# A change to a kernel

A Trainium2 kernel in raw Bass. Each change is traced through the code before it is run; then its result is given, and at the end why.

## The inputs

The reference program's inputs, by name, type and shape:

~~~text
x: float32 [1250, 512]
src: int32 [41250]
dst: int32 [41250]
edge_attr_8: float32 [41250, 8]
L0_gnn_ln_g: float32 [512]
L0_gnn_ln_b: float32 [512]
L0_gnn_Wq: float32 [512, 512]
L0_gnn_bq: float32 [512]
L0_gnn_Wk: float32 [512, 512]
L0_gnn_bk: float32 [512]
L0_gnn_Wv: float32 [512, 512]
L0_gnn_bv: float32 [512]
L0_gnn_W1: float32 [512, 512]
L0_gnn_b1: float32 [512]
L0_gnn_W2: float32 [512, 512]
L0_gnn_b2: float32 [512]
L0_mix_Wq: float32 [512, 512]
L0_mix_bq: float32 [512]
L0_mix_Wk: float32 [512, 512]
L0_mix_bk: float32 [512]
L0_mix_Wv: float32 [512, 512]
L0_mix_bv: float32 [512]
L0_mix_Wp: float32 [512, 512]
L0_mix_bp: float32 [512]
~~~

## The kernel

This version passes the check below. Parts that the changes do not touch are left out, as marked.

~~~python
import concourse.bass as bass
from concourse import mybir
from contextlib import ExitStack
F32 = mybir.dt.float32
BF16 = mybir.dt.bfloat16
I32 = mybir.dt.int32
U32 = mybir.dt.uint32
ALU = mybir.AluOpType
ACT = mybir.ActivationFunctionType
AX = mybir.AxisListType
N, D, H = 1250, 512, 8
HD = D // H
E = 41250
P = 128
NT = 10
NP = NT * P
LAST = N - (NT - 1) * P
KC = D // P
# ... lines 19 to 23 left out
QL = 125
CJ = 15
NCH = 22
# ... lines 27 to 34 left out
EMPTY = 1.2345678
# ... lines 36 to 45 left out
GT = E // QL
# ... lines 47 to 76 left out
        self.eng, self.sem, self.n = eng, sem, 0
# ... lines 78 to 80 left out
    def link(self, instruction):
        self.inc(instruction)
        self.eng.wait_ge(self.sem, self.n)
# ... lines 84 to 121 left out
def gps_layer(nc, x, src, dst, w_edge, ln_g, ln_b, Wq, bq, Wk, bk, Wv, bv, W1, b1, W2, b2,
              mWq, mbq, mWk, mbk, mWv, mbv, mWp, mbp, out):
    ctx = ExitStack()
    with ctx:
        ctx.enter_context(nc.allow_non_contiguous_dma(reason="columns of biases; rows of edges"))
        def sb(name, shape, dt=F32):
            return ctx.enter_context(nc.sbuf_tensor(name, shape, dt))
        def sem(name):
            return ctx.enter_context(nc.semaphore(name))
# ... lines 131 to 138 left out
        QT = sb("QT", [P, KC, NP])
        V = sb("V", [P, NT, D])
        QMN = sb("QMN", [P, KC * NP])
# ... lines 142 to 189 left out
        slot = [ar(2048 * i, 2048).rearrange("p (k n) -> p k n", k=KC) for i in range(4)]
        xnT = ar(8192, 5120).rearrange("p (k n) -> p k n", k=KC)
        x2T = [ar(13312 + 2048 * i, 2048).rearrange("p (k n) -> p k n", k=KC) for i in range(2)]
        ta = ar(17408, 2048).rearrange("p (t d) -> p t d", t=4)
        stg = [ar(19520 + 512 * i, 512) for i in range(2)]
        crow = ar(19520, P, 6 * KC)
        folds = [ar(19520 + 512 * i, 512) for i in range(2)]
        ball = ar(20488, 512)
        KM = [ar(13312 + 512 * i, 512) for i in range(2)]
        VM = [ar((14336, 19456)[i], 520).rearrange("p (h c) -> p h c", h=H) for i in range(2)]
        zK = ar(19976, 512)
        eK = ar(20488, 512)
        eQ = [ar(17408 + 1024 * i, 512) for i in range(2)]
        rQ = [ar(17920 + 1024 * i, 512) for i in range(2)]
        KVW = ar(8192, 2048).rearrange("p (k n) -> p k n", k=KC)
        W1T = ar(10240, 2048).rearrange("p (k n) -> p k n", k=KC)
        sWq, sWk, sWv, sMq = slot
        sMk, sMv, sMp, sW1 = slot[0], slot[1], slot[2], slot[3]
        sW2 = ar(14856, 2048).rearrange("p (k n) -> p k n", k=KC)
        W12 = slot[1]
        kvBD = ar(12288, 512).rearrange("p (k n) -> p k n", k=KC)
        kvT = ar(12800, 512).rearrange("p (k n) -> p k n", k=KC)
        ksE = ar(17408, KC * 32).rearrange("p (k h) -> p k h", k=KC)
        dT = ar(17952, NP)
        zN = ar(21032, NT * H).rearrange("p (t h) -> p t h", t=NT)
        zb = [ar(19520 + 512 * i, 512) for i in range(2)]
        iota_i = ar(20544, 330).bitcast(I32)
        steps1250 = ar(20874, 330)
        lists = ar(21204, 10 * SLOTS, QL).rearrange("p (i s) -> p i s", s=SLOTS)
        QM = QMN[:, :].rearrange("p (k n) -> p k n", k=KC)
        num = QMN[:, :].rearrange("p (t d) -> p t d", t=NT)
        key = QMN[0:QL, 0:NCH * WIN].rearrange("p (k w) -> p k w", w=WIN)
        r2B = QMN[:, 1760:3040]
        same = QMN[0:QL, 3040:3520].bitcast(BF16).rearrange("p (j h) -> p j h", j=CJ)
        loser = QMN[0:QL, 3520:3850].rearrange("p (k j) -> p k j", k=NCH)
        e1 = QMN[0:QL, 4000:4330]
        e2 = QMN[0:QL, 4330:4660]
        zeq = QMN[0:QL, 4330:4660].rearrange("p (k j) -> p k j", k=NCH)
        cell = QMN[0:QL, 4660:4990].rearrange("p (k j) -> p k j", k=NCH)
        oneslot = QMN[0:QL, 0:SLOTS * X].rearrange("p (s x) -> p s x", s=SLOTS)
        oc1 = QMN[0:QL, 4000:4160].rearrange("p (c s) -> p c s", c=NT)
        cum = QMN[0:QL, 4160:4320].rearrange("p (c s) -> p c s", c=NT)
        slm = QMN[0:QL, 4320:4480].rearrange("p (c s) -> p c s", c=NT)
        dmx = QMN[0:QL, 4480:4640].rearrange("p (c s) -> p c s", c=NT)
        tot = QMN[0:QL, 3040:3050]
        adj = QMN[0:QL, 3056:3066]
        sW = V[0:QL, 0:4, :].rearrange("p t d -> p (t d)")[:, 0:NCH * WIN].bitcast(I32).rearrange("p (k w) -> p k w", w=WIN)
        dW = V[0:QL, 4:8, :].rearrange("p t d -> p (t d)")[:, 0:NCH * WIN].bitcast(I32).rearrange("p (k w) -> p k w", w=WIN)
        dwin = KT[0:QL, 0:2, :].rearrange("p k n -> p (k n)")[:, 0:NCH * WIN].rearrange("p (k w) -> p k w", w=WIN)
        dtmp = QMN[0:QL, 4000:4330].rearrange("p (k j) -> p k j", k=NCH)
        wchk = V[0:QL, 0:6, :].rearrange("p t d -> p (t d)")[:, 0:330 * H].rearrange("p (t h) -> p t h", h=H)
        wide = [ar(a, 512) for a in (0, 512, 1024, 1536, 20544, 21056, 19520, 20032)]
        payf = pay[:, :, :, :].rearrange("p r j h -> p (r j h)")
        narrow = [ar(384 * i, 384) for i in range(5)] + [payf[:, 512:896], wide[6], payf[:, 896:1280]]
        PT = [[[half[2 * i + hh] for hh in range(2)] for i in range(4)] for half in (wide, wide, narrow)]
        Wt = [ar(15392, 4096).rearrange("p (d h) -> p d h", h=H), ar(4096, 4096).rearrange("p (d h) -> p d h", h=H)]
        sets = [[ar(a + 512 * hh, 512) for hh in range(2)] for a in (8192, 9216)] + [[bias_row[1 + hh][:, :] for hh in range(2)]] + [[ar(12288 + 512 * hh, 512) for hh in range(2)]]
        tight = [[ar(8192 + 672 * i + 336 * hh, 336) for hh in range(2)] for i in range(3)]
        ws = [sets, sets, [tight[0], tight[1], sets[2], tight[2]]]
        KVx = [ar(10240 + 1024 * i, 1024) for i in range(3)]
        KTx = [ar(13312 + 440 * i, 440).rearrange("p (k n) -> p k n", k=KC) for i in range(2)]
        pen = [ar(14192 + 256 * i, 256).bitcast(BF16) for i in range(2)]
        tb = ar(14704, 512)
        fo = payf[:, 0:512]
        te = ar(20544, 512)
        te_last, tb_last = ar(15392, 512), ar(15904, 512)
        tm = ar(20032, 512)
        y51 = ar(20544, 408).rearrange("p (t c) -> p t c", t=8)
        hot = ar(20960, 384).rearrange("p (t c) -> p t c", t=8)
        dig = ar(21344, 96).rearrange("p (t c) -> p t c", t=8)
        di = ar(21440, 96).bitcast(I32).rearrange("p (t c) -> p t c", t=8)
        g_src = ar(8192, GT, QL).bitcast(I32)
        g_dst = ar(8522, GT, QL).bitcast(I32)
        g_w = ar(8852, GT * H, QL)
        g_q = ar(11492, 512)
        g_kv = ar(12004, 1024, QL)
        g_st = ar(13028, SW)
        g_r = ar(13556, D + H, QL)
        g_b = ar(14076, H * QL, QL).rearrange("p (h e) -> p h e", h=H)
        g_pen = ar(15076, QL, QL)
        g_eq = ar(15201, QL, QL)
        g_of, g_last = ar(15326, 1, QL), ar(15327, 1, QL)
        g_sc, g_ws, g_tm, g_mn = (ar(15328 + 8 * i, H, QL) for i in range(4))
        g_df, g_ex = (ar(15360 + 16 * i, 16, QL) for i in range(2))
        g_prod = ar(19520, 512)
        g_new = ar(20032, SW, QL)
        g_o, g_d, g_wi = (ar(20560 + i, 1, QL).bitcast(U32) for i in range(3))
        g_rec = ar(20563, H)
        g_init = ar(20571, SW)
        bank = [ctx.enter_context(nc.psum_tensor(f"bank{i}", [P, 512], F32)) for i in range(8)]
        s_const = sem("consts_ready")
        s_zt = sem("empty_tile_ready")
        s_pad = sem("pads_ready")
        s_edges = sem("edges_loaded")
        s_x = [sem(f"x_loaded{j}") for j in range(3)]
        s_xb = sem("x_loaded_first_half")
        s_xpad = sem("x_padded")
        s_col = sem("columns_loaded")
        s_colp = sem("columns_turned")
        s_cols = sem("columns_ready")
        s_row = sem("rows_loaded")
        s_w4 = [sem(f"weights_loaded{i}") for i in range(4)]
        s_mk_l, s_mv_l, s_mp_l, s_w1_l, s_w2_l, s_b2_l, s_mbp_l = (sem(n) for n in (
            "mk_loaded", "mv_loaded", "mp_loaded", "w1_loaded", "w2_loaded", "b2_loaded", "mbp_loaded"))
        s_empty = [sem(f"emptied{i}") for i in range(4)]
        s_pay = [sem(f"weights_of_edges{i}") for i in range(4)]
        s_idx = sem("cells_ready")
        s_sc = [sem(f"scattered{i}") for i in range(2)]
        s_lists = sem("losers_listed")
        s_wx = sem("loser_weights")
        s_xs = sem("losers_scattered")
        s_tot = sem("loser_totals")
        s_base = sem("loser_bases")
        s_hot = sem("loser_slots_ready")
        s_xdp = sem("loser_destinations")
        s_xd = sem("loser_index_ready")
        s_viol = sem("violations_ready")
        s_flagp = sem("violations_summed")
        s_flag = sem("flag_ready")
        s_chk = sem("weights_to_check_loaded")
        s_kvx = [sem(f"loser_rows_loaded{i}") for i in range(3)]
        s_d, s_a, s_p = sem("dve_chain"), sem("act_chain"), sem("pool_chain")
        s_mvr = sem("moments_ready")
        s_sq1 = sem("root1_ready")
        s_v2 = sem("var2_ready")
        s_sq2 = sem("root2_ready")
        s_r2 = sem("gain2_ready")
        s_r2p = sem("gain2_spread")
        s_r2b = sem("gain2_row_ready")
        s_xn = sem("normed")
        s_res = sem("residual_ready")
        s_tt = sem("transposed")
        s_ta = sem("transposes_taken")
        s_td = sem("inputs2_ready")
        s_pr = sem("projected")
        s_pf = [sem(f"projection_taken{i}") for i in range(4)]
        s_bp = sem("biases_folded")
        s_fq = sem("query_parts_copied")
        s_fk = sem("key_parts_copied")
        s_be = sem("biases_ready")
        s_krow = sem("k_rows_staged")
        s_kvst = [sem(f"kv_rows_stored{i}") for i in range(2)]
        s_vst = sem("v_rows_stored")
        s_mqn = sem("mix_q_min")
        s_mqe = sem("mix_q_parts")
        s_qm = sem("mix_q_ready")
        s_mkn = sem("mix_k_min")
        s_mke = sem("mix_k_exp")
        s_km = sem("mix_k_ready")
        s_kv = sem("mix_kv_summed")
        s_kve = sem("mix_kv_ready")
        s_z = sem("mix_z_ready")
        s_zb = sem("mix_z_copied")
        s_wl = [sem(f"tile_loaded{i}") for i in range(2)]
        s_laid = sem("mask_laid")
        s_pen = sem("mask_ready")
        s_s = [sem(f"scores_ready{i}") for i in range(4)]
        s_bk = [sem(f"bank_read{i}") for i in range(NB)]
        s_nm = sem("shift_ready")
        s_exp = sem("exp_ready")
        s_t = sem("probs_transposed")
        s_pv = sem("values_summed")
        s_vfa = sem("first_values_kept")
        s_vfd = sem("values_merged")
        s_df = sem("shift_change_ready")
        s_fo = sem("shift_factor_ready")
        s_r = sem("inverse_ready")
        s_fp = sem("factor_spread")
        s_rb = sem("inverse_copied")
        s_rp = sem("inverse_spread")
# ... lines 360 to 387 left out
        def view(ap, offset, dims):
            return bass.AP(tensor=ap.tensor, offset=offset, ap=[list(d) for d in dims])
        def scattered(eng, k):
            for i in range(2):
                n = (k + 1 - i) // 2
                if n > 0:
                    eng.wait_ge(s_sc[i], 16 * CJ * n)
        def taken(eng, what):
            r = PROJ_OF[what]
            eng.wait_ge(s_pf[r % 4], r // 4 + 1)
        def use(what):
            return bank[USE_OF[what] % NB][:, :]
        def read(what):
            return s_bk[USE_OF[what] % NB]
        def free(eng, what):
            r = USE_OF[what]
            if r >= NB:
                eng.wait_ge(s_bk[r % NB], r // NB)
        def gone(eng, what):
            r = USE_OF[what]
            eng.wait_ge(s_bk[r % NB], r // NB + 1)
        @block.sync
        def _(sp):
            tabz = w_tab.rearrange("(p r c) h -> p r (c h)", p=P, r=NT)
            wq = w_edge.rearrange("(k q j) h -> k q j h", k=NCH, q=QL)
            def load_edges():
                for a, to in ((src, sW), (dst, dW)):
                    sp.dma_start(to[:, 1:NCH, :], view(a, CE - HALO, ((CJ, QL), (CE, NCH - 1), (1, WIN)))).then_inc(s_edges, 16)
                    sp.dma_start(to[5:QL, 0, :], view(a, 5 * CJ - HALO, ((CJ, QL - 5), (1, WIN)))).then_inc(s_edges, 16)
                sp.wait_ge(s_pad, 2)
                for a, to in ((src, sW), (dst, dW)):
                    for q in range(5):
                        sp.dma_start(to[q:q + 1, 0, HALO - CJ * q:WIN], view(a, 0, ((1, 1), (1, CJ * (q + 1))))).then_inc(s_edges, 16)
            def empty(k):
                if k == 0:
                    sp.wait_ge(s_zt, 1)
                if k >= 4:
                    sp.wait_ge(s_empty[k % 4], emptied(k - 4))
                a = EDGE[k - 1] if k else 0
                n = (EDGE[k] - a) * H
                parts = PARTS[k]
                for i in range(parts):
                    b, m = a * H + n // parts * i, n // parts
                    sp.dma_start(tabz[:, :, b:b + m], ztile[:, 0:m].unsqueeze(1).to_broadcast([P, NT, m])).then_inc(s_empty[k % 4], 16)
            def load_weights_of_edges(k):
                if k > 4:
                    scattered(sp, max(k - RING + 1, (k - 3) * 5 // 8))
                sp.dma_start(pay[0:QL, k % RING, :, :], wq[k]).then_inc(s_pay[k % 4], 16)
            sp.dma_start(sWk, wv(Wk)).then_inc(s_w4[1], 16)
            load_edges()
            for k in range(3):
                load_weights_of_edges(k)
                empty(k)
            sp.wait_ge(s_idx, 1)
            sp.dma_start(wchk, w_edge.rearrange("(p t) h -> p t h", p=QL)).then_inc(s_chk, 16)
            load_weights_of_edges(3)
            empty(3)
            for k in range(4, NCH):
                sp.wait_ge(s_pay[k % 4], 16 * (k // 4))
                load_weights_of_edges(k)
                empty(k)
            tabw = w_tab.rearrange("(t p c) h -> t p (c h)", p=P, c=COLS)
            def load_tile(w):
                g, c = w // NT, w % NT
                d0, n = GROUPS[g]
                if c == 0:
                    scattered(sp, READY[g])
                    if g == 2:
                        sp.wait_ge(s_xs, 16 * SLOTS)
                if w == 0:
                    sp.wait_ge(s_pr, PROJ_OF["kvw", KC - 1] + 1)
                if w >= 2:
                    sp.wait_ge(s_nm, 4 * (w - 1))
                sp.dma_start(Wt[w % 2][:, 0:n, :].rearrange("p d h -> p (d h)"), tabw[c, :, d0 * H:(d0 + n) * H]).then_inc(s_wl[w % 2], 16)
            def store(b):
                sp.wait_ge(s_fin, b + 1)
                c0, n = FIN[b]
                if b:
                    sp.dma_start(out[(NT - 1) * P:N, :], XRES[0:LAST, NT - 1, :]).then_inc(s_out, 16)
                    n -= 1
                sp.dma_start(out[c0 * P:(c0 + n) * P, :].rearrange("(t p) d -> p t d", p=P), XRES[:, c0:c0 + n, :]).then_inc(s_out, 16)
            sp.wait_ge(s_flag, 1)
            with sp.If(sp.value_load(flag[0:1, 0:1], min_val=0, max_val=P) > 0):
                scattered(sp, NCH - 1)
                sp.wait_ge(s_xs, 16 * SLOTS)
            for w in range(NW):
                load_tile(w)
            for b in range(2):
                store(b)
            sp.wait_ge(s_out, 48)
        @block.gpsimd
        def _(pool):
            pool.memset(ztile[:, :], EMPTY).then_inc(s_zt, 1)
            pool.memset(ident[:, :], 0.0).then_inc(s_const, 1)
            pool.memset(tri[:, :], 1.0).then_inc(s_const, 1)
            pool.memset(ones[:, :], 1.0).then_inc(s_const, 1)
            pool.memset(eps_c[:, :], EPS).then_inc(s_const, 1)
            pool.iota(iota_i[:, :], [[1250, 330]], base=1, channel_multiplier=0).then_inc(s_const, 1)
            pool.wait_ge(s_const, 5)
            pool.affine_select(out=ident[:, :], in_=ident[:, :], compare_op=ALU.not_equal, fill=1.0,
                               base=0, pattern=[[-1, P]], channel_multiplier=1).then_inc(s_const, 1)
            pool.affine_select(out=tri[:, :], in_=tri[:, :], compare_op=ALU.is_gt, fill=0.0,
                               base=0, pattern=[[1, QL]], channel_multiplier=-1).then_inc(s_const, 1)
            pool.tensor_copy(steps1250[:, :], iota_i[:, :]).then_inc(s_const, 1)
            pool.wait_ge(s_const, 8)
# ... lines 493 to 499 left out
            for k in range(NCH):
# ... lines 501 to 504 left out
                pool.wait_ge(s_idx, k + 1)
# ... lines 506 to 510 left out
            for j in range(SLOTS):
                pool.indirect_dma_start(out=wx[:, j, :], out_offset=None, in_=w_edge,
                                        in_offset=bass.IndirectOffsetOnAxis(ap=e_idx[:, j:j + 1], axis=0),
                                        bounds_check=E - 1, oob_is_err=False).then_inc(s_wx, 16)
# ... lines 515 to 519 left out
            def general():
# ... lines 521 to 524 left out
                pool.dma_start(g_w, w_edge.rearrange("(p t) h -> p (t h)", p=QL)).then_inc(s_gl, 16)
# ... lines 526 to 574 left out
                pool.indirect_dma_start(out=KVx[c % 3][0:X, :], out_offset=None, in_=kv_rows,
                                        in_offset=bass.IndirectOffsetOnAxis(ap=xd[:, c:c + 1], axis=0),
                                        bounds_check=N - 1, oob_is_err=False).then_inc(s_kvx[c % 3], 16)
            pool.wait_ge(s_lg, 1)
            for c in range(FIN[0][1]):
                pool.tensor_scalar(XRES[:, c, :], XRES[:, c, :], lr[:, 2, c:c + 1], lr[:, 3, c:c + 1], ALU.mult, ALU.add).then_inc(s_o, 1)
        @block.scalar
        def _(act):
            ch = Count(act, s_a)
            act.wait_ge(s_xpad, 1)
            def load_x(j):
                t0, n = PIECES[j]
                full = n if j < 2 else n - 1
                act.dma_start(XRES[:, t0:t0 + full, :], x[t0 * P:(t0 + full) * P, :].rearrange("(t p) d -> p t d", p=P)).then_inc(s_x[j], 16)
                if j == 2:
                    act.dma_start(XRES[0:LAST, NT - 1, :], x[(NT - 1) * P:N, :]).then_inc(s_x[j], 16)
            act.dma_start(XRES[:, 0:2, :], x[0:2 * P, :].rearrange("(t p) d -> p t d", p=P)).then_inc(s_xb, 16)
            act.dma_start(XRES[:, 2:4, :], x[2 * P:4 * P, :].rearrange("(t p) d -> p t d", p=P)).then_inc(s_x[0], 16)
            act.dma_start(sWq, wv(Wq)).then_inc(s_w4[0], 16)
            for i, a in enumerate((ln_g, ln_b, bq, bk, mbq, b1)):
                act.dma_start(crow[KC * i:KC * i + KC, :], a.rearrange("(k p) -> k p", p=P)).then_inc(s_col, 16)
            load_x(1)
            def roots(j):
                t0, n = PIECES[j]
                act.wait_ge(s_mvr, t0 + n)
                act.activation(sq[:, 0, t0:t0 + n], MV[:, t0:t0 + n, 1], ACT.Sqrt, bias=eps_c[:, :]).then_inc(s_sq1, 1)
                act.wait_ge(s_v2, j + 1)
                act.activation(sq[:, 1, t0:t0 + n], v2[:, t0:t0 + n], ACT.Sqrt, bias=eps_c[:, :]).then_inc(s_sq2, 1)
            def residual(j):
                t0, n = PIECES[j]
                for t in range(t0, t0 + n):
                    act.wait_ge(s_xn, t + 1)
                    act.activation(XRES[:, t, :], XRES[:, t, :], ACT.Identity, bias=shift[:, t:t + 1], scale=gain[:, t:t + 1]).then_inc(s_res, 1)
            def gain_row(j):
                t0, n = PIECES[j]
                act.wait_ge(s_r2p, j + 1)
                act.activation(r2B[:, t0 * P:(t0 + n) * P], bank[6][:, 0:n * P], ACT.Copy).then_inc(s_r2b, 1)
            def take_x(j):
                t0, n = PIECES[j]
                for k in range(KC):
                    tau = TAU_OF["x", j, k]
                    act.wait_ge(s_tt, tau + 1)
                    act.activation(xnT[:, k, t0 * P:(t0 + n) * P], bank[tau % 2][:, 0:n * P], ACT.Copy).then_inc(s_ta, 1)
            def take_q(j):
                t0, n = PIECES[j]
                for m in range(KC):
                    r = PROJ_OF["q", j, m]
                    act.wait_ge(s_pr, r + 1)
                    if j == 0 and m == 0:
                        act.wait_ge(s_be, 1)
                    act.activation(QT[:, m, t0 * P:(t0 + n) * P], bank[2 + r % 4][:, 0:n * P], ACT.Identity,
                                   bias=qbias[:, m:m + 1], scale=SCALE).then_inc(s_pf[r % 4], 1)
                    if ("q", j, m) in K_BEHIND:
                        k_rows(K_BEHIND["q", j, m])
            def k_rows(t):
                tau = TAU_OF["k", t]
                r = rows_of(t)
                act.wait_ge(s_tt, tau + 1)
                if t >= 2:
                    act.wait_ge(s_kvst[t % 2], 16 * (t // 2))
                act.activation(stg[t % 2][0:r, :], bank[tau % 2][0:r, :], ACT.Copy).then_inc(s_ta, 1)
                act.wait_ge(s_ta, tau + 1)
                act.dma_start(kv_rows[t * P:t * P + r, 0:D], stg[t % 2][0:r, :]).then_inc(s_kvst[t % 2], 16)
                taken(act, ("v", t))
                act.dma_start(kv_rows[t * P:t * P + r, D:2 * D], V[0:r, t, :]).then_inc(s_vst, 16)
            roots(0)
            act.wait_ge(s_bp, 2)
            act.activation(folds[1], bank[5][:, :], ACT.Copy).then_inc(s_fk, 1)
            gain_row(0)
            take_x(0)
            act.dma_start(sWv, wv(Wv)).then_inc(s_w4[2], 16)
            roots(1)
            for i, a in enumerate((bv, mbk, mbv)):
                act.dma_start(bias_row[i][:, :], a.partition_broadcast(P)).then_inc(s_row, 16)
            load_x(2)
            act.dma_start(sMq, wv(mWq)).then_inc(s_w4[3], 16)
            residual(0)
            for j in range(3):
                take_q(j)
                if j < 2:
                    gain_row(j + 1)
                    take_x(j + 1)
                if j == 0:
                    roots(2)
                if j < 2:
                    residual(j + 1)
                for t in ((), (2, 3, 4, 5), (7, 8))[j]:
                    k_rows(t)
            act.wait_ge(s_pr, PROJ_OF["mq", 0, 0])
            act.dma_start(sMk, wv(mWk)).then_inc(s_mk_l, 16)
            act.dma_start(sMv, wv(mWv)).then_inc(s_mv_l, 16)
            act.dma_start(sMp, wv(mWp)).then_inc(s_mp_l, 16)
            act.mul(mqneg[:, :], cols[:, 4, :], -1.0).then_inc(s_a, 1)
            act.wait_ge(s_a, 1)
            def mix_q(j):
                t0, n = PIECES[j]
                for m in range(KC):
                    r = PROJ_OF["mq", j, m]
                    i = j * KC + m
                    act.wait_ge(s_pr, r + 1)
# ... lines 675 to 779 left out
            def normed():
                act.wait_ge(s_lg, 2)
                for c in range(FIN[1][0], NT):
                    act.activation(XRES[:, c, :], XRES[:, c, :], ACT.Identity, bias=lr[:, 3, c:c + 1], scale=lr[:, 2, c:c + 1]).then_inc(s_ol, 1)
# ... lines 784 to 829 left out
            normed()
        @block.tensor
        def _(pe):
# ... lines 833 to 1023 left out
            def general():
                for c in range(NT):
                    if c:
                        pe.wait_ge(s_g0, c + 1)
                    for k in range(KC):
                        last = nc.tensor.transpose(bank[0][:, k * P:(k + 1) * P], QT[:, k, c * P:(c + 1) * P], ident[:, :])
# ... lines 1030 to 1058 left out
            def scores(d):
# ... lines 1060 to 1065 left out
                for p in (2 * q, 2 * q + 1):
# ... lines 1067 to 1069 left out
                    qs = [QT[64 * hh:64 * hh + 64, p, c * P:(c + 1) * P] for hh in range(2)]
# ... lines 1071 to 1099 left out
            def values(u):
# ... lines 1101 to 1110 left out
                for i, (a, rws, t) in enumerate(bl):
                    for hh in range(2):
                        h = 2 * p + hh
                        v = V[0:rws, t, h * HD:(h + 1) * HD] if t is not None else KVx[c % 3][0:rws, D + h * HD:D + (h + 1) * HD]
# ... lines 1115 to 1145 left out
                w, q = d // 2, d % 2
                if d < ND:
                    scores(d)
                if q == 0 and 2 * NT <= w - 2 < NW - 1:
                    inverse(w - 2)
                if q == 1 and NT <= w - 1 < NW:
                    factor(w - 1)
                if d == ND + 1:
                    values(NU - 2)
                    values(NU - 1)
                    inverse(NW - 1)
                if q == 1 and 2 * NT <= w - 2 < NW:
                    ffn(w - 2)
                if q == 1 and 2 * NT <= w + 1 < NW:
                    loser_k(w + 1)
                if 1 <= d <= ND:
                    transposes(d - 1)
                if 2 <= d <= ND:
                    values(2 * d - 4)
                    values(2 * d - 3)
        @block.vector
        def _(dve):
            ch = Count(dve, s_d)
            v = nc.vector
            ch.link(v.memset(sW[0:5, 0, :], -1))
            v.memset(dW[0:5, 0, :], -1).then_inc(s_pad, 1)
            v.memset(pay[96:P, :, :, :], 0.0).then_inc(s_pad, 1)
            v.memset(XRES[96:P, NT - 1, :], 0.0).then_inc(s_xpad, 1)
            v.memset(idx[96:P, :, :], int(FAR))
            v.memset(viol[:, :], 0.0)
            v.memset(wx[:, :, :], 0.0)
            def edges():
                dve.wait_ge(s_edges, 16 * 14)
                v.tensor_copy(oc[:, :, :], sW[:, :, HALO:WIN])
                ch.link(v.tensor_copy(dc[:, :, :], dW[:, :, HALO:WIN]))
                v.scalar_tensor_tensor(out=key, in0=sW, scalar=float(N), in1=dW, op0=ALU.mult, op1=ALU.add)
                v.tensor_copy(dwin, dW)
                ch.link(v.scalar_tensor_tensor(out=cell, in0=oc[:, :, :], scalar=float(COLS), in1=dc[:, :, :], op0=ALU.mult, op1=ALU.add))
            def detect(k):
                span = view(key, key.offset + k * WIN + 1, (key.ap[0], (1, CJ), (1, HALO - 1)))
                ch.link(v.tensor_tensor(same, span, key[:, k, HALO:WIN].unsqueeze(2).to_broadcast([QL, CJ, HALO - 1]), ALU.is_equal))
                ch.link(v.tensor_reduce(loser[:, k, :], same, AX.X, ALU.max))
                ch.link(v.scalar_tensor_tensor(out=loser[:, k, :], in0=dc[:, k, :], scalar=float(AHEAD[k]), in1=loser[:, k, :], op0=ALU.is_ge, op1=ALU.max))
                v.scalar_tensor_tensor(out=idx[0:QL, k, :], in0=loser[:, k, :], scalar=FAR, in1=cell[:, k, :], op0=ALU.mult, op1=ALU.add).then_inc(s_idx, 1)
            def order_checks():
                ch.link(v.tensor_tensor(dtmp, dwin[:, :, HALO:WIN], dwin[:, :, HALO - 1:WIN - 1], ALU.is_lt))
                ch.link(v.tensor_reduce(viol[:, 1:2], dtmp, AX.XY, ALU.max))
                ch.link(v.tensor_tensor(dtmp, dwin[:, :, HALO:WIN], dwin[:, :, 0:CJ], ALU.is_equal))
                ch.link(v.tensor_reduce(viol[:, 2:3], dtmp, AX.XY, ALU.max))
            def marker_check():
                dve.wait_ge(s_chk, 16)
                ch.link(v.tensor_scalar(zeq[:, :, :].rearrange("p k j -> p (k j)"), wchk[:, :, 0], EMPTY, None, ALU.is_equal))
                ch.link(v.tensor_reduce(viol[:, 6:7], zeq, AX.XY, ALU.max))
            def place_checks():
                ch.link(v.tensor_tensor(dtmp, dc[:, :, :], limits[0:QL, :].unsqueeze(2).to_broadcast([QL, NCH, CJ]), ALU.is_ge))
                ch.link(v.tensor_reduce(viol[:, 3:4], dtmp, AX.XY, ALU.max))
                for i in range(2):
                    ch.link(v.tensor_reduce(viol[:, 4 + i:5 + i], dc[:, READY[i]:NCH, :], AX.XY, ALU.min))
                    ch.link(v.tensor_scalar(viol[:, 4 + i:5 + i], viol[:, 4 + i:5 + i], float(GROUPS[i + 1][0]), None, ALU.is_lt))
            def moments(j):
                t0, n = PIECES[j]
                dve.wait_ge(s_xb if j == 0 else s_x[j], 32 if j == 2 else 16)
                for t in range(t0, t0 + n):
                    if t == 2:
                        dve.wait_ge(s_x[0], 16)
                    ch.link(v.bn_stats(stat[:, :], XRES[:, t, :]))
                    ch.inc(v.bn_aggr(MV[:, t, :], stat[:, :]))
                    dve.wait_ge(s_d, ch.n)
                v.memset(df[:, 0, 0:1], 0.0).then_inc(s_mvr, n)
                dve.wait_ge(s_sq1, j + 1)
                a, b = t0, t0 + n
                ch.link(v.reciprocal(r1[:, a:b], sq[:, 0, a:b]))
                ch.link(v.tensor_tensor(v2[:, a:b], r1[:, a:b], r1[:, a:b], ALU.mult))
                v.tensor_tensor(v2[:, a:b], v2[:, a:b], MV[:, a:b, 1], ALU.mult).then_inc(s_v2, 1)
                v.scalar_tensor_tensor(out=shift[:, a:b], in0=MV[:, a:b, 0], scalar=-1.0, in1=r1[:, a:b], op0=ALU.mult, op1=ALU.mult)
                ch.link(v.tensor_scalar(gain[:, a:b], r1[:, a:b], 1.0, None, ALU.add))
            def normed(j):
                t0, n = PIECES[j]
                if j:
                    dve.wait_ge(s_tt, TAU_OF["x", j - 1, KC - 1] + 1)
                for i in range(n):
                    t = t0 + i
                    v.tensor_scalar(ta[:, i, :], XRES[:, t, :], MV[:, t, 0:1], r1[:, t:t + 1], ALU.subtract, ALU.mult).then_inc(s_xn, 1)
                dve.wait_ge(s_sq2, j + 1)
                v.reciprocal(r2[:, t0:t0 + n], sq[:, 1, t0:t0 + n]).then_inc(s_r2, 1)
            def take_x(j):
                t0, n = PIECES[j]
                if j == 2:
                    dve.wait_ge(s_pr, PROJ_OF["v", 3] + 1)
                dve.wait_ge(s_r2b, j + 1)
                for k in range(KC):
                    tau = TAU_OF["x", j, k]
                    dve.wait_ge(s_ta, tau + 1)
                    v.scalar_tensor_tensor(out=x2T[j % 2][:, k, 0:n * P], in0=xnT[:, k, t0 * P:(t0 + n) * P], scalar=cols[:, 0, k:k + 1],
                                           in1=r2B[:, t0 * P:(t0 + n) * P], op0=ALU.mult, op1=ALU.mult).then_inc(s_td, 1)
            def fold_parts():
                dve.wait_ge(s_bp, 1)
                v.tensor_copy(folds[0], bank[7][:, :]).then_inc(s_fq, 1)
            def fold_sums():
                dve.wait_ge(s_bp, 3)
                ch.link(v.tensor_tensor(qbias[:, :], bank[7][:, 0:KC], cols[:, 2, :], ALU.add))
                v.tensor_scalar(qbias[:, :], qbias[:, :], SCALE, None, ALU.mult).then_inc(s_be, 1)
                v.tensor_tensor(kbias[:, :], bank[7][:, KC:2 * KC], cols[:, 3, :], ALU.add).then_inc(s_be, 1)
                dve.wait_ge(s_be, 2)
            def fold_row():
                dve.wait_ge(s_bp, 4)
                dve.wait_ge(s_row, 48)
                ch.link(v.tensor_tensor(bias_row[0][:, :], bank[7][:, :], bias_row[0][:, :], ALU.add))
            def take_k(j, m):
                t0, n = PIECES[j]
                a, b = t0 * P, min((t0 + n) * P, N)
                r = PROJ_OF["k", j, m]
                dve.wait_ge(s_pr, r + 1)
                v.tensor_scalar(KT[:, m, a:b], bank[2 + r % 4][:, 0:b - a], kbias[:, m:m + 1], None, ALU.add).then_inc(s_pf[r % 4], 1)
            def take_v(t):
                r = PROJ_OF["v", t]
                dve.wait_ge(s_pr, r + 1)
                v.tensor_tensor(V[:, t, :], bank[2 + r % 4][:, :], bias_row[0][:, :], ALU.add).then_inc(s_pf[r % 4], 1)
            dve.wait_ge(s_const, 14)
            v.tensor_copy(identb[:, :], ident[:, :])
            ch.link(v.tensor_reduce(fourth[:, :], ident[:, :].rearrange("p (k h) -> p h k", k=KC)[:, 0:H, :], AX.X, ALU.add))
            moments(0)
            normed(0)
            dve.wait_ge(s_colp, 1)
            v.tensor_copy(cols[:, :, :].rearrange("p i k -> p (i k)"), bank[7][:, 32:32 + 6 * KC]).then_inc(s_cols, 1)
            dve.wait_ge(s_cols, 1)
            fold_parts()
            take_x(0)
            fold_sums()
# ... lines 1275 to 1307 stand in the diff
                ch.link(v.tensor_scalar(out_, out_, RNE, None, ALU.add))
                ch.link(v.tensor_scalar(out_, out_, RNE, None, ALU.subtract))
            flat = lambda a: a.rearrange("p k j -> p (k j)")
            for i, c in enumerate((dc, oc)):
                ch.link(v.tensor_tensor(e1, flat(c[:, :, :]), steps1250[0:QL, :], ALU.add))
                ch.link(v.tensor_tensor(e1, e1, flat(loser), ALU.mult))
                ch.link(v.max(top[:, i, 0:8], e1))
                ch.link(v.match_replace(e2, top[:, i, 0:8], e1, 0.0))
                ch.link(v.max(top[:, i, 8:16], e2))
            ch.link(v.tensor_reduce(viol[:, 7:8], flat(loser), AX.X, ALU.add))
            ch.link(v.tensor_scalar(viol[:, 7:8], viol[:, 7:8], float(SLOTS), None, ALU.is_gt))
            ok, rest, pf, dl, ol, tc_, chn, ei, sl, bad = (lists[:, i, :] for i in range(10))
            ch.link(v.tensor_scalar(ok, top[:, 0, :], 0.5, None, ALU.is_gt))
            ch.link(v.tensor_scalar(bad, ok, -1.0, -FAR, ALU.add, ALU.mult))
            ch.link(v.tensor_scalar(rest, top[:, 0, :], -1.0, None, ALU.add))
            whole(pf, rest, (N - 1) / 2, N)
            ch.link(v.scalar_tensor_tensor(out=dl, in0=pf, scalar=-float(N), in1=rest, op0=ALU.mult, op1=ALU.add))
            ch.link(v.tensor_scalar(rest, top[:, 1, :], -1.0, None, ALU.add))
            ch.link(v.scalar_tensor_tensor(out=ol, in0=pf, scalar=-float(N), in1=rest, op0=ALU.mult, op1=ALU.add))
            whole(chn, pf, (CJ - 1) / 2, CJ)
            whole(tc_, ol, (P - 1) / 2, P)
            ch.link(v.scalar_tensor_tensor(out=ei, in0=chn, scalar=float(CE - CJ), in1=pf, op0=ALU.mult, op1=ALU.add))
            ch.link(v.tensor_scalar(ei, ei, lane[0:QL, 0:1], None, ALU.add))
            v.tensor_tensor(e_idx[:, :], ei, bad, ALU.add).then_inc(s_lists, 1)
            ch.link(v.tensor_tensor(oc1, tc_.unsqueeze(1).to_broadcast([QL, NT, SLOTS]), iota[0:QL, 0:NT].unsqueeze(2).to_broadcast([QL, NT, SLOTS]), ALU.is_equal))
            ch.link(v.tensor_tensor(oc1, oc1, ok.unsqueeze(1).to_broadcast([QL, NT, SLOTS]), ALU.mult))
            ch.link(v.tensor_tensor_scan(flat(cum), flat(oc1), ones[:, 0:1].to_broadcast([QL, NT * SLOTS]), 0.0, ALU.add, ALU.mult))
            v.tensor_reduce(tot, oc1, AX.X, ALU.add).then_inc(s_tot, 1)
            dve.wait_ge(s_tot, 1)
            ch.link(v.tensor_tensor(adj, tot, cum[:, :, SLOTS - 1], ALU.subtract))
            ch.link(v.tensor_tensor(dmx, oc1, dl.unsqueeze(1).to_broadcast([QL, NT, SLOTS]), ALU.mult))
            dve.wait_ge(s_base, 1)
            ch.link(v.tensor_tensor(adj, bank[7][0:QL, 0:NT], adj, ALU.add))
            ch.link(v.tensor_reduce(viol[:, 8:9], bank[7][0:QL, 16:16 + NT], AX.X, ALU.max))
            ch.link(v.tensor_scalar(viol[:, 8:9], viol[:, 8:9], float(X), None, ALU.is_gt))
            ch.link(v.tensor_tensor(slm, cum, adj.unsqueeze(2).to_broadcast([QL, NT, SLOTS]), ALU.add))
            ch.link(v.tensor_tensor(slm, slm, oc1, ALU.mult))
            ch.link(v.tensor_reduce(sl, slm.rearrange("p c s -> p s c"), AX.X, ALU.add))
            ch.link(v.tensor_scalar(sl, sl, -1.0, None, ALU.add))
            ch.link(v.scalar_tensor_tensor(out=rest, in0=ol, scalar=float(COLS), in1=sl, op0=ALU.mult, op1=ALU.add))
            ch.link(v.tensor_scalar(rest, rest, float(N), None, ALU.add))
            v.tensor_tensor(w_idx[:, :], rest, bad, ALU.add).then_inc(s_lists, 1)
            v.tensor_tensor(oneslot, sl.unsqueeze(2).to_broadcast([QL, SLOTS, X]), iota[0:QL, 0:X].unsqueeze(1).to_broadcast([QL, SLOTS, X]), ALU.is_equal).then_inc(s_hot, 1)
            v.tensor_reduce(viol[:, 0:1], viol[:, 1:9], AX.X, ALU.max).then_inc(s_viol, 1)
            dve.wait_ge(s_xdp, 1)
            v.tensor_copy(xd[:, :], bank[7][0:X, 32:32 + NT]).then_inc(s_xd, 1)
            dve.wait_ge(s_flagp, 1)
# ... lines 1355 to 1428 left out
            def general():
# ... lines 1430 to 1442 left out
                with dve.Fori(0, GT) as i:
# ... lines 1444 to 1449 left out
                    gc.link(v.tensor_scalar(g_eq, bank[0][0:QL, 0:QL], g_of, None, ALU.is_equal))
# ... lines 1451 to 1493 left out
            def mask(w):
                n = GROUPS[w // NT][1]
                dve.wait_ge(s_wl[w % 2], 16 * (w // 2 + 1))
                v.tensor_scalar(pen[w % 2][:, 0:n], Wt[w % 2][:, 0:n, 0], EMPTY, -BIG, ALU.is_equal, ALU.mult).then_inc(s_pen, 1)
# ... lines 1498 to 1590 left out
            def digits(b):
# ... lines 1592 to 1610 left out
                ch.link(v.tensor_tensor(hb, iota[:, 0:16].unsqueeze(1).unsqueeze(1).to_broadcast([P, n, 2, 16]),
                                        dg[:, :, 9:11].unsqueeze(3).to_broadcast([P, n, 2, 16]), ALU.is_equal))
# ... lines 1613 to 1711 left out
~~~

## The check

Each version is built for the chip and then run in the instruction-level simulator with its race detector on. The run must end, and the outputs must be finite and agree with the reference within bounds. A version can fail by a data race, a semaphore race, a deadlock, NaN or inf, wrong values, a read of memory that it has not written, or a refusal by the build. The simulator fills memory that was never written with NaN and refuses most reads of bytes that still belong to an earlier tile.

## Change 1, to the kernel above

~~~diff
--- before.py
+++ after.py
@@ -1275,33 +1275,46 @@
             moments(1)
             normed(1)
             edges()
+            take_k(0, 0)
+            take_k(0, 1)
             detect(0)
+            take_k(0, 2)
             detect(1)
-            order_checks()
-            for m in range(KC):
-                take_k(0, m)
-                detect(2 + m)
+            take_k(0, 3)
             moments(2)
             take_x(1)
             fold_row()
+            take_v(0)
+            take_v(1)
+            normed(2)
+            detect(2)
+            take_v(2)
+            order_checks()
+            take_v(3)
+            for k in range(3, 7):
+                detect(k)
             marker_check()
-            for t in range(4):
-                take_v(t)
-                if t == 1:
-                    normed(2)
-                detect(6 + t)
-            for m in range(KC):
+            for k in range(7, 10):
+                detect(k)
+            take_k(1, 0)
+            take_x(2)
+            for m in range(1, KC):
                 take_k(1, m)
-                detect(10 + m)
-            take_x(2)
+                detect(9 + m)
             for t in range(4, 8):
                 take_v(t)
-                detect(10 + t)
-            for m in range(KC):
-                take_k(2, m)
-                detect(18 + m)
-            for t in range(8, NT):
-                take_v(t)
+                detect(9 + t)
+            detect(17)
+            detect(18)
+            take_k(2, 0)
+            take_k(2, 1)
+            detect(19)
+            take_k(2, 2)
+            take_k(2, 3)
+            detect(20)
+            take_v(8)
+            detect(21)
+            take_v(9)
             place_checks()
             def whole(out_, in_, less, per):
                 ch.link(v.tensor_scalar(out_, in_, -less, 1.0 / per, ALU.add, ALU.mult))
~~~

### Trace

1. The diff, hunk by hunk.
 - `take_k(0, 0..3)` now come right after `edges()`, around `detect(0)` and `detect(1)`. They touch KT columns 0 to 511, banks 2 to 5, `s_pr` and `s_pf`.
 - `order_checks()` moves from after `detect(1)` to after `take_v(2)`. It touches `dwin`, `dtmp` and `viol`.
 - `take_v(0..3)` move ahead of `marker_check()`. They touch V tiles 0 to 3. `marker_check` touches `wchk`, `zeq`, `viol[:, 6:7]` and `s_chk`.
 - `normed(2)` stays after `take_v(1)`. It touches `ta` and `s_xn`.
 - `take_x(2)` moves from after `take_k(1, 3)` to after `take_k(1, 0)`. It touches `x2T[0]` and `s_td`.
 - The `detect` calls are spread differently, touching `key`, `same`, `loser`, `idx` and `s_idx`.

2. Is every `detect(k)` still called once and in order? The sequence is 0, 1, 2, then 3 to 6, then 7 to 9. `detect(9 + m)` for m = 1..3 gives 10, 11, 12. `detect(9 + t)` for t = 4..7 gives 13 to 16. Then come 17, 18, 19, 20 and 21. That is 22 calls, equal to NCH, so `pool.wait_ge(s_idx, k + 1)` keeps its meaning.

3. Are the takes complete? `take_k(0, ·)` has four calls. `take_k(1, ·)` has 0, then 1 to 3. `take_k(2, ·)` has four. `take_v` runs 0 to 3, 4 to 7, 8 and 9. The relative order is k0, v0..3, k1, v4..7, k2, v8..9, as before, so the `s_pf` counts agree.

4. Who reads the bytes that `take_k(0, ·)` overwrites? `dwin = KT[0:QL, 0:2, :]`, flattened, first NCH*WIN floats. `edges()` writes it with `v.tensor_copy(dwin, dW)`. `key` uses the same count from QMN column 0, and `r2B` begins at 1760, so the window region is about 1760 floats at most. `take_k(0, 0)` has t0 = 0 and n = 4 (the x0 piece covers tiles 0 to 3), so it writes `KT[:, 0, 0:512]`, which is the first 512 floats of `dwin`. In the old order `order_checks()` read `dwin` before that write. In the new order it runs after all four `take_k(0, ·)`.

5. What follows from step 4? `v.tensor_tensor(dtmp, dwin[:, :, HALO:WIN], dwin[:, :, HALO - 1:WIN - 1], ALU.is_lt)` compares K values, which are not sorted. `viol[:, 1:2]` almost surely becomes 1, and `viol[:, 0:1]` takes the maximum, so the flag is raised. SP and other engines then branch, as in `with sp.If(... > 0)`, and the fallback `general()` is likely taken. Its bodies are mostly left out, so whether its output would still agree is not decided here. The check's logic is broken in any case, with DVE order alone giving finite but foreign operands.

6. Who else writes V while the `take_v` calls run? `wchk = V[0:QL, 0:6, :]`, first 330 * 8 = 2640 floats. One tile is 512 floats, so this covers tiles 0 to 4 whole and 80 floats of tile 5. SP does `sp.wait_ge(s_idx, 1)` and then `sp.dma_start(wchk, ...).then_inc(s_chk, 16)`. The DMA may therefore start once `detect(0)` is complete.

7. Which wait orders the landing of that DMA with a V write? Among the printed DVE lines only `dve.wait_ge(s_chk, 16)` in `marker_check` consumes `s_chk`. Before, it stood ahead of `for t in range(4): take_v(t)`. Now `take_v(0)`, `take_v(1)`, `take_v(2)` and `take_v(3)` all stand before it. The waits met between `detect(0)` and `take_v(0)` are `s_pr` in the takes, then `s_x[2]` and `s_sq1` in `moments(2)`, `s_r2b` and `s_ta` in `take_x(1)`, and `s_bp` and `s_row` in `fold_row`.

8. Could one of those carry the DMA's completion indirectly? `s_x[2]` and `s_row` count DMAs issued from Activation, and `s_pr`, `s_ta`, `s_r2b`, `s_sq1` and `s_bp` come from compute engines. In the printed SP code the loads after `wchk` are `load_weights_of_edges(3)` and `empty(3)`, which increment `s_pay` and `s_empty`. Even their completion would say nothing: "DMA: Bandwidth & Descriptors" in the Trainium skill says DMAs are not ordered with each other and that only the full increment of the DMA's own semaphore means its data landed. PE could carry it through its own wait on `s_chk`. Its projection lines are left out, but those projections read neither `wchk` nor `w_edge`, and the marker check belongs to DVE.

9. The collision with numbers. `take_v(0)` writes V[:, 0, :], floats 0 to 511 on 128 partitions, while the DMA writes the same floats on partitions 0 to 124. This is an unordered write against write. `take_v(1)` to `take_v(3)` repeat it up to float 2047. If the DMA lands late, V holds edge weights; if early, `marker_check` reads V values in `wchk[:, :, 0]` for tiles 0 to 3. For t = 0 to 3, Activation's `k_rows` also stores `V[0:r, t, :]` to `kv_rows` after `taken(act, ("v", t))`, a read that nothing orders with the DMA.

10. Is the start of the DMA safe against `edges()` reading `sW` and `dW`? `detect(0)` follows the linked op of `edges()`, and the `s_idx` wait stands before the DMA. Closed.

11. Does `take_x(2)` deadlock after only `take_k(1, 0)`? It waits on `s_pr` for ("v", 3), already taken, then on `s_r2b` >= 3 and `s_ta`. Activation reaches `gain_row(2)` after `take_q(1)`. With four banks and k(1, 0) freed, the q projections fit even if q and k alternate. The PE position of the x2 transposes relative to k(1, 3) is left out, so a hang remains possible but unshown. It would come after `take_v(0)` anyway.

12. `order_checks` writes `dtmp` at QMN 4000 to 4329, and `zeq` starts at 4330; `same` at 3040 begins where `r2B` ends. No new overlap there.

13. Weighing. The overwritten `dwin` misleads a flag, with a fallback that may hide it. The V writes before the `s_chk` wait are unordered with the SP DMA on the printed lines, on every schedule, and a race detector meets them at `take_v(0)`. The forecast is a data race on V between the `wchk` load and `take_v`.

Verdict before the run: it fails with a data race (chance of passing: 3 in 100).

### Result

The version failed with a data race.

~~~text
RaceCondition: Single-core race (core 0)
WRITE(V) without proper synchronization with prior op WRITE(V) that updates weights_to_check_loaded to 16, but this WRITE only waited on weights_to_check_loaded >= 0. The prior op is SDMA packets on HWDGE queue of SP (qSPDynamicHW) engines 0,1,2,3,4 (#22 on engine 0).
Prior Instruction I-77 :  SP DMACopy wait:S[cells_ready]>=1 out=[dt.float32@V_set:[[5120, 125], [1, 2640]]] in=[dt.float32@in_edge_attr_8_dram_set:[[2640, 125], [1, 2640]]] queue=qSPDynamicHW mode=Copy oob_is_err=True cce_op=AluOpType.bypass single_packet=False ant_dge_precooked=True  update:S[weights_to_check_loaded]+=16
Current Instruction I-8049 : DVE TensorTensor wait:S[projected]>=9 out=[dt.float32@V_set:[[5120, 128], [1, 512]]] in=[dt.float32@bank2_set:[[512, 128], [1, 512]], dt.float32@bias_row0_set:[[512, 128], [1, 512]]] op=AluOpType.add  update:S[projection_taken0]++1
~~~

## Trying a fix

Steps 6, 7 and 9 found it: I-77 is the `wchk` load, I-8049 `take_v(0)`, with `weights_to_check_loaded` waited to 0 instead of 16. `marker_check()` must finish before `take_v(0)`. Step 4's `dwin` slip likewise needs `order_checks()` before `take_k(0, 0)`.

~~~diff
--- before.py
+++ after.py
@@ -1276,4 +1276,5 @@
             normed(1)
             edges()
+            order_checks()
             take_k(0, 0)
             take_k(0, 1)
@@ -1285,4 +1286,5 @@
             take_x(1)
             fold_row()
+            marker_check()
             take_v(0)
             take_v(1)
@@ -1290,9 +1292,7 @@
             detect(2)
             take_v(2)
-            order_checks()
             take_v(3)
             for k in range(3, 7):
                 detect(k)
-            marker_check()
             for k in range(7, 10):
                 detect(k)
~~~

The wait for 16 and the linked read of `wchk` now precede every V write, and both linked reads of `dwin` precede the K writes. SP can issue the load because `detect(0)` comes earlier; no count changes, and `dtmp` and `zeq` stay disjoint from live regions. The remaining risk is `take_x(2)` after only `take_k(1, 0)`: a left-out PE order that needs another K bank freed first would deadlock. A pass is likelier. Chance of passing: 77 in 100.

The patched version passed the check.

The run confirms that the wait before `take_v(0)` removes the reported race, and that `take_x(2)` after `take_k(1, 0)` does not hang in the simulator; it was not run on a chip. The `order_checks()` hunk had no run of its own. The patch cures the fault and gives up the later places of both checks. "every V write" is too wide: `v.memset(sW[0:5, 0, :], -1)` and the edge loads write V earlier. Naming `take_v(0)` rests on left-out `PROJ_OF`, though very likely.

## Why change 1 failed

The message reports a write to V that does not wait on the load's semaphore. By the Trainium skill's DMA page the full completion increment tells that the data landed, and no smaller value does. The unchanged kernel was protected because `marker_check()` stood ahead of all `take_v` calls. A chip is exposed too: a late load leaves edge weights in V, and an early one lets the marker check read projected values.

The trace in hindsight. The forecast was right, by steps 6, 7 and 9. Step 8 goes too far, for a chip, in "Even their completion would say nothing": the skill's DMA page makes the increment a strongly ordered write, landing after every earlier write of that SDMA engine, though data writes are not ordered with each other. The message puts the `wchk` load on engines 0 to 4, and by that page's rule the later 125-partition `pay` load runs on the same five. No printed DVE line waits on `s_pay`, so the finding stands. Step 8's view of PE rested on left-out lines; the message settles it. Step 7's list of waits leaves out those on `s_d`, which on the printed lines only DVE instructions raise, and step 8's list of later SP transfers leaves out the loop over `k` from 4 and the tile loads; neither omission alters the finding.

To carry over. When calls are reordered around a function that contains the only wait on a load's semaphore, check every read or write of the load's destination bytes that now comes before that wait and may come after the load has started. For every view that is read later than before, check which writes to its bytes now come first.
